# A change to a kernel

A Trainium2 kernel in raw Bass. Each change is traced through the code before it is run; then its result is given, and at the end why.

## The inputs

From the reference program:

~~~python
kernel_name = 'mk_seq_preln_d1_jaxref_r8_187753'
_drawn_inputs = setup_inputs
def setup_inputs(seed: int=0):
    np.random.seed(seed)
    _w = jnp.asarray
    def _L0_attn_setup():
        import jax, jax.numpy as jnp
        import numpy as np
        N, L, D_IN, H, HD, D_OUT = (4, 256, 128, 16, 64, 128)
        DIM = H * HD
        key = jax.random.key(seed)
        ks = jax.random.split(key, 5)
        s_in = 1.0 / np.sqrt(D_IN)
        s_d = 1.0 / np.sqrt(DIM)
        return {'data': jax.random.normal(ks[0], (N, L, D_IN), jnp.float32), 'W_qkv': jax.random.uniform(ks[1], (D_IN, 3 * DIM), jnp.float32, -s_in, s_in), 'b_qkv': jax.random.uniform(ks[2], (3 * DIM,), jnp.float32, -s_in, s_in), 'W_out': jax.random.uniform(ks[3], (DIM, D_OUT), jnp.float32, -s_d, s_d), 'b_out': jax.random.uniform(ks[4], (D_OUT,), jnp.float32, -s_d, s_d)}
    _L0_attn_in = _L0_attn_setup()
    def _L0_ffn_setup():
        import jax, jax.numpy as jnp
        import numpy as np
        E = 8
        H = 128
        M = 256
        K = 2
        SE = 1
        BSZ, SEQ = (2, 128)
        W_SCALE = 0.02
        key = jax.random.key(seed)
        ks = jax.random.split(key, 9)
        return {'x': jax.random.normal(ks[0], (BSZ, SEQ, H), jnp.float32), 'gate_w': jax.random.normal(ks[1], (E, H), jnp.float32) * W_SCALE, 'beta': jnp.zeros((E,), jnp.float32), 'gate_proj_w': jax.random.normal(ks[2], (E, H, M), jnp.float32) * W_SCALE, 'up_proj_w': jax.random.normal(ks[3], (E, H, M), jnp.float32) * W_SCALE, 'down_proj_w': jax.random.normal(ks[4], (E, M, H), jnp.float32) * W_SCALE, 'shared_gate_w': jax.random.normal(ks[5], (SE, H, M), jnp.float32) * W_SCALE, 'shared_up_w': jax.random.normal(ks[6], (SE, H, M), jnp.float32) * W_SCALE, 'shared_down_w': jax.random.normal(ks[7], (SE, M, H), jnp.float32) * W_SCALE}
    _L0_ffn_in = _L0_ffn_setup()
    _d = {'L0_attn_data': _L0_attn_in['data'], 'L0_attn_W_qkv': _L0_attn_in['W_qkv'], 'L0_attn_b_qkv': _L0_attn_in['b_qkv'], 'L0_attn_W_out': _L0_attn_in['W_out'], 'L0_attn_b_out': _L0_attn_in['b_out'], 'L0_ffn_gate_w': _L0_ffn_in['gate_w'], 'L0_ffn_beta': _L0_ffn_in['beta'], 'L0_ffn_gate_proj_w': _L0_ffn_in['gate_proj_w'], 'L0_ffn_up_proj_w': _L0_ffn_in['up_proj_w'], 'L0_ffn_down_proj_w': _L0_ffn_in['down_proj_w'], 'L0_ffn_shared_gate_w': _L0_ffn_in['shared_gate_w'], 'L0_ffn_shared_up_w': _L0_ffn_in['shared_up_w'], 'L0_ffn_shared_down_w': _L0_ffn_in['shared_down_w']}
    _x0 = _d['L0_attn_data']
    _d['L0_attn_data'] = jax.random.normal(jax.random.fold_in(jax.random.key(seed), 1), (8, 512, 128), dtype=_x0.dtype)
    del _x0
    return _d
def setup_inputs(seed=0):
    import zlib
    import numpy as np
    out = dict(_drawn_inputs(seed))
    spreads = {'L0_ffn_beta': (0.0, 0.8)}
    factors = {'L0_attn_W_qkv': 3.154,
     'L0_attn_b_out': 3.063,
     'L0_ffn_gate_w': 8.0,
     'L0_ffn_gate_proj_w': 8.0,
     'L0_ffn_up_proj_w': 8.0,
     'L0_ffn_down_proj_w': 8.0,
     'L0_ffn_shared_gate_w': 6.906,
     'L0_ffn_shared_up_w': 6.82,
     'L0_ffn_shared_down_w': 6.831}
    for name, (base, spread) in spreads.items():
        noise = np.random.default_rng([zlib.crc32(name.encode()), seed]).standard_normal(out[name].shape)
        drawn = base * np.exp(spread * noise) if base else spread * noise
        out[name] = jnp.asarray(drawn.astype(out[name].dtype))
    for name, factor in factors.items():
        out[name] = (out[name] * factor).astype(out[name].dtype)
    return out
~~~

## The kernel

This version passes the check below. Parts that the changes do not touch are left out, as marked.

~~~python
import concourse.bass as bass
from concourse import mybir
from contextlib import ExitStack
def preln_attention_moe_kernel(
    nc, x_in, w_qkv, b_qkv, w_out, b_out, gate_w, beta, gate_proj, up_proj, down_proj,
    shared_gate, shared_up, shared_down, out,
):
    fp32, fp32r, fp16, u32 = mybir.dt.float32, mybir.dt.float32r, mybir.dt.float16, mybir.dt.uint32
    ALU, ACT, AX = mybir.AluOpType, mybir.ActivationFunctionType, mybir.AxisListType
    NB, L, D = x_in.shape
    P = 128
    T = NB * L
    NT = T // P
    HD = 64
    DIM = w_out.shape[0]
    NPAIR = DIM // (2 * HD)
    KT = L // P
    NE, M = gate_w.shape[0], gate_proj.shape[2]
    MT = M // P
    EX = NE + 1
    UNITS = NB * NPAIR
    EPS = 1e-5
    SCALE = float(HD) ** -0.5
    SHIFT = 32.0
# ... lines 25 to 27 left out
    with ctx:
# ... lines 29 to 32 left out
        def bank(name, cols=512):
            return ctx.enter_context(nc.psum_tensor(name, [P, cols], fp32))
        def wait(eng, s, n):
            if not isinstance(n, int) or n > 0:
                eng.wait_ge(s, n)
# ... lines 38 to 44 left out
        QK = 2 * 2 * L
        qk = R1[:, 0:4 * QK].rearrange("p (b h s q) -> p b h s q", b=2, h=2, s=4)
        q1, q2, k1, k2 = (qk[:, :, :, j] for j in range(4))
        o = 4 * QK
        wqk = R1[:, o:o + 4096].rearrange("p (r s d) -> p r s d", r=NPAIR, s=4)
        wv_hi = R1[:, o + 4096:o + 5120]
        wv_lo = R1[:, o + 5120:o + 6144]
# ... lines 52 to 56 left out
        nat = R2[:, 0:2048].rearrange("p (s q) -> p s q", s=4)
        oT = R2[:, 2048:3072].rearrange("p (s q) -> p s q", s=2)
        r_wqk = R2[:, 3072:4096].rearrange("p (b s d) -> p b s d", b=2, s=4)
        h_sp = R2[:, :].rearrange("p (b s m q) -> p b s m q", b=2, s=2, m=MT)
        r_x = sb("r_x", [P, 2, D], fp32r)
        r_wo = sb("r_wo", [P, 2, 2, D], fp32r)
        r_b = sb("r_b", [P, 2, 2], fp32)
        VD = 2 * HD + 1
        r_v = sb("r_v", [P, KT, 2, 2, VD], fp16)
        m_row = sb("m_row", [KT, 2, P], fp32r)
        e32 = x_res[:, 0:16, :].rearrange("p (a t) d -> p a (t d)", a=2)
        o_sb = x_res[:, 16:16 + KT, :]
        prob = sb("prob", [P, 2, 2, KT, L], fp16)
        VW = 2 * KT * 2 * NPAIR
        v_all = sb("v_all", [P, VW * VD], fp16)
        v_hl = v_all[:, :].rearrange("p (t h d) -> p t h d", t=2 * KT, d=VD)
        v32 = v_all[:, :].bitcast(fp32)
        sq = prob[:, :, :, :, :].rearrange("p a b c d -> p (a b c d)").bitcast(fp32)
        mx = sb("mx", [P, 2, KT], fp32)
        rec = sb("rec", [P, KT], fp32)
        ident = sb("ident", [P, P], fp32)
# ... lines 78 to 86 left out
        banks = [bank(f"bank{i}") for i in range(2)]
        s_bank = [bank(f"scores{i}", 1024) for i in range(2)]
        o_bank, x_bank = bank("o_bank"), bank("x_bank")
# ... lines 90 to 94 left out
        s_tr, s_xh, s_xl = sem("x_transposed"), sem("x_hi"), sem("x_lo")
# ... lines 96 to 98 left out
        def layernorm(dve, base, first):
            n = base
            for g in range(4):
                a, b = g * GT, (g + 1) * GT
                if first:
                    dve.wait_ge(s_x[g], 16)
                bc = lambda t: t[:, a:b].unsqueeze(2).to_broadcast([P, GT, D])
                dve.reduce_sum(mu[:, a:b], x_res[:, a:b, :], AX.X).then_inc(s_ln, 1)
                n += 1
                dve.wait_ge(s_ln, n)
                dve.tensor_scalar(mu[:, a:b], mu[:, a:b], 1.0 / D, None, ALU.mult).then_inc(s_ln, 1)
# ... lines 110 to 113 left out
            for g in range(4):
                a, b = g * GT, (g + 1) * GT
                bc = lambda t: t[:, a:b].unsqueeze(2).to_broadcast([P, GT, D])
                dve.wait_ge(s_sq, (0 if first else 4) + g + 1)
                dve.reduce_sum(var[:, a:b], sq[:, a * D:b * D].rearrange("p (t d) -> p t d", d=D), AX.X).then_inc(s_ln, 1)
                n += 1
                dve.wait_ge(s_ln, n)
                dve.tensor_scalar(var[:, a:b], var[:, a:b], 1.0 / D, EPS, ALU.mult, ALU.add).then_inc(s_ln, 1)
                n += 1
                dve.wait_ge(s_std, (0 if first else 4) + g + 1)
# ... lines 124 to 126 left out
                dve.tensor_tensor(xn[:, a:b, :], xn[:, a:b, :], bc(rstd), ALU.mult).then_inc(s_ln, 1)
                n += 1
            return n
        LN_STEPS = 4 * 3 + 4 * 4
        def layernorm_act(act, base, first):
            for g in range(4):
                act.wait_ge(s_ln, base + 3 * (g + 1))
                act.activation(sq[:, g * GT * D:(g + 1) * GT * D],
                               yT[:, g * GT * D:(g + 1) * GT * D], ACT.Square).then_inc(s_sq, 1)
            for g in range(4):
                act.wait_ge(s_ln, base + 12 + 4 * g + 2)
                act.activation(var[:, g * GT:(g + 1) * GT], var[:, g * GT:(g + 1) * GT],
                               ACT.Sqrt).then_inc(s_std, 1)
        def transpose_pe(pe, base, done):
            for b in range(NB):
                pe.wait_ge(s_ln, base + 12 + 4 * (b // 2 + 1))
                if done + b >= 2:
                    pe.wait_ge(s_xl, done + b - 1)
                for t in range(KT):
                    last = pe.transpose(banks[b % 2][:, t * P:(t + 1) * P], xn[:, KT * b + t, :], ident[:, :])
                last.then_inc(s_tr, 1)
        def transpose_hi(act, done):
            for b in range(NB):
                act.wait_ge(s_tr, done + b + 1)
                act.activation(xT_hi[:, b * L:(b + 1) * L], banks[b % 2][:, :], ACT.Copy).then_inc(s_xh, 1)
        def transpose_lo(dve, done):
            for b in range(NB):
                dve.wait_ge(s_xh, done + b + 1)
                dve.tensor_tensor(xT_lo[:, b * L:(b + 1) * L], banks[b % 2][:, :],
                                  xT_hi[:, b * L:(b + 1) * L], ALU.subtract).then_inc(s_xl, 1)
        with nc.Block() as block:
            @block.sync
            def _(sp):
                for g in range(4):
                    sp.dma_start(x_res[:, g * GT:(g + 1) * GT, :], x_tok[:, g * GT:(g + 1) * GT, :]).then_inc(s_x[g], 16)
                sp.dma_start(raw_w, w_qkv).then_inc(s_wraw, 16)
                sp.dma_start(raw_wo, w_out.rearrange("(r p) d -> p r d", p=P)).then_inc(s_wraw, 16)
                with nc.allow_non_contiguous_dma(reason="biases by partition"):
                    for s in range(2):
                        sp.dma_start(bqk[:, :, s], b_qkv[s * DIM:(s + 1) * DIM].rearrange("(r p) -> p r", p=P)).then_inc(s_bias, 16)
                    sp.dma_start(bv[:, :], b_qkv[2 * DIM:].rearrange("(r p) -> p r", p=P)).then_inc(s_bias, 16)
                    sp.dma_start(bo[:, :], b_out.rearrange("(p o) -> p o", o=1)).then_inc(s_bias, 16)
                    sp.dma_start(gwT[:, :], gate_w.rearrange("e h -> h e")).then_inc(s_small, 16)
                    sp.dma_start(beta_b[:, :], beta.rearrange("(o e) -> o e", o=1).to_broadcast([P, NE])).then_inc(s_small, 16)
            @block.gpsimd
            def _(pool):
                pool.memset(ident[:, :], 0.0).then_inc(s_cst, 1)
                pool.wait_ge(s_cst, 1)
                pool.affine_select(out=ident[:, :], in_=ident[:, :], compare_op=ALU.not_equal, fill=1.0,
                                   base=0, pattern=[[-1, P]], channel_multiplier=1).then_inc(s_cst, 1)
                pool.wait_ge(s_wraw, 32)
                wq3 = raw_w.rearrange("p (s r d) -> p s r d", s=3, r=NPAIR)
                parts = [(wqk[:, :, 0, :], wqk[:, :, 1, :], wq3[:, 0]), (wqk[:, :, 2, :], wqk[:, :, 3, :], wq3[:, 1]),
                         (wv_hi.rearrange("p (r d) -> p r d", r=NPAIR), wv_lo.rearrange("p (r d) -> p r d", r=NPAIR), wq3[:, 2]),
                         (wo[:, :, 0, :], wo[:, :, 1, :], raw_wo)]
                for hi, lo, raw in parts:
                    pool.tensor_copy(hi, raw).then_inc(s_wsp, 1)
                for n, (hi, lo, raw) in enumerate(parts):
                    pool.wait_ge(s_wsp, n + 1)
                    pool.tensor_tensor(lo, raw, hi, ALU.subtract).then_inc(s_wsp, 1)
            @block.vector
            def _(dve):
                dve.memset(k2[HD:HD + 1].bitcast(fp32), 1.0).then_inc(s_wb, 1)
                layernorm(dve, 0, True)
                transpose_lo(dve, 0)
                dve.wait_ge(s_wb, 2)
                dve.wait_ge(s_bias, 64)
                dve.tensor_tensor(wb[:, :], x_bank[:, 0:1], bo[:, :], ALU.add).then_inc(s_cst, 1)
            @block.scalar
            def _(act):
                layernorm_act(act, 0, True)
                transpose_hi(act, 0)
            @block.tensor
            def _(pe):
                pe.wait_ge(s_cst, 2)
                transpose_pe(pe, 0, 0)
                pe.wait_ge(s_wraw, 32)
                pe.wait_ge(s_bias, 64)
                for r in range(NPAIR):
# ... lines 206 to 249 stand in the diff
            R = HD + 1
            for t in range(2):
                c = (2 * half + t) * P
                dst = s_bank[half][:, t * L:(t + 1) * L]
                pe.matmul(dst, k1[:, par, h, c:c + P], q1[:, par, h, :], start=True, stop=False)
                last = pe.matmul(dst, k2[0:R, par, h, c:c + P], q2[0:R, par, h, :], start=False, stop=True)
            last.then_inc(s_sm, 1)
        def pe_pv(pe, u, par, h, qs):
            if qs[0] == 0:
                pe.wait_ge(s_pl, 4 * u + 2 * h + 2)
                pe.wait_ge(s_lv, 16 * (u // 2 + 1))
                wait(pe, s_on, 2 * u + h)
            for q in qs:
                dst = o_bank[:, q * (HD + 1):(q + 1) * (HD + 1)]
                for t in range(KT):
                    hi = prob[:, 0, h, t, q * P:(q + 1) * P]
                    lo = prob[:, 1, h, t, q * P:(q + 1) * P]
                    v = r_v[:, t, par, h, :]
                    pe.matmul(dst, hi, v[:, 0:HD + 1], start=(t == 0), stop=False)
                    pe.matmul(dst[:, 0:HD], hi, v[:, HD + 1:], start=False, stop=False)
                    last = pe.matmul(dst, lo, v[:, 0:HD + 1], start=False, stop=(t == KT - 1))
            if qs[-1] == KT - 1:
                last.then_inc(s_pv, 1)
        def pe_ot(pe, u, before, n):
            wait(pe, before, n)
            pe.wait_ge(s_on, 2 * u + 2)
# ... lines 276 to 330 stand in the diff
            if half == 0:
                wait(act, s_pv, 2 * u + h - 1)
            act.activation(e32[:, half, :], s_bank[half][:, :], ACT.Exp, scale=SCALE)
            dst = prob[:, 0, h, 2 * half:2 * half + 2, :].rearrange("p t q -> p (t q)")
            act.activation(dst, s_bank[half][:, :], ACT.Exp, scale=SCALE).then_inc(s_exp, 1)
# ... lines 336 to 343 stand in the diff
            act.activation(oT[:, 0], x_bank[:, :], ACT.Copy).then_inc(s_oh, 1)
        def v_slot(u, c, part, eng=None):
            W = NPAIR * VD
# ... lines 347 to 353 stand in the diff
            act.activation(dst, x3, ACT.Copy).then_inc(s_vh, 1)
# ... lines 355 to 388 stand in the diff
            o3 = o_bank[:, 0:KT * (HD + 1)].rearrange("p (q d) -> p q d", d=HD + 1)
            dve.reciprocal(rec[:, :].unsqueeze(2), o3[:, :, HD:HD + 1]).then_inc(s_rec, 1)
            dve.wait_ge(s_rec, 2 * u + h + 1)
            wait(dve, s_ot, u)
            dve.tensor_tensor(o_sb[:, :, h * HD:(h + 1) * HD], o3[:, :, 0:HD],
                              rec[:, :].unsqueeze(2).to_broadcast([P, KT, HD]), ALU.mult).then_inc(s_on, 1)
        def dve_ol(dve, u):
            dve.wait_ge(s_oh, u + 1)
            wait(dve, s_y, u)
            dve.tensor_tensor(oT[:, 1], x_bank[:, :], oT[:, 0].bitcast(fp32), ALU.subtract).then_inc(s_ol, 1)
        def dve_ya(dve, u):
            n = (u // NPAIR) * L
            y = yT[:, n:n + L] if isinstance(n, int) else yT[:, bass.ds(dve.snap(n), L)]
            dve.wait_ge(s_y, u + 1)
            dve.tensor_tensor(y, x_bank[:, :], y, ALU.add).then_inc(s_ya, 1)
        def dve_vl(dve, u, c):
            src, dst = v_slot(u, c, 0, dve), v_slot(u, c, 1, dve)
# ... lines 406 to 430 stand in the diff
                    pool.wait_ge(s_exp, 4 * u + 2 * h + half + 1)
                    if half == 0:
                        wait(pool, s_pv, 2 * u + h - 1)
                    view = lambda s: prob[:, s, h, 2 * half:2 * half + 2, :].rearrange("p t q -> p (t q)")
                    pool.tensor_tensor(view(1), e32[:, half, :], view(0), ALU.subtract).then_inc(s_pl, 1)
        def move(eng, dst, src):
            if src.dtype == fp32r:
                dst, src = dst.bitcast(fp32), src.bitcast(fp32)
            return eng.dma_start(dst, src)
        def put(sp, u, par, h):
            if h == 0:
                sp.wait_ge(s_kl, u + 1)
            if not (isinstance(u, int) and u < 2):
# ... lines 444 to 452 stand in the diff
        def two(t, n):
            return t[:, n:n + 2] if isinstance(n, int) else t[:, bass.ds(n, 2)]
        def ld_wqk(sp, u):
            wait(sp, s_kl, u)
            move(sp, r_wqk, two(wqk, u % NPAIR)).then_inc(s_lw, 16)
            move(sp, r_b[:, :, :], two(bqk, u % NPAIR)).then_inc(s_lw, 16)
        def ld_wo(sp, u):
            wait(sp, s_y, u)
            move(sp, r_wo[:, :, :, :], two(wo, u % NPAIR)).then_inc(s_lo, 16)
        def ld_x(sp, u):
            wait(sp, s_v, CH + u)
            t = ((u // NPAIR + 1) % NB) * KT + (u % NPAIR) // 2
            src = xT[:, :, t * P:(t + 1) * P] if isinstance(t, int) else xT[:, :, bass.ds(t * P, P)]
            move(sp, r_x[:, :, :], src).then_inc(s_lx, 16)
        def ld_v(sp, u):
            if isinstance(u, int) and u == 0:
                sp.wait_ge(s_vl0, CH)
            wait(sp, s_pv, 2 * u)
            wait(sp, s_vl, 2 * u)
            n, r = u // NPAIR, u % NPAIR
            src = v_all[:, :].rearrange("p (b t r w) -> p b r t w", b=2, t=KT, r=NPAIR // 2)
            dst = r_v[:, :, :, :, :].rearrange("p t r h d -> p t (r h d)")
            if isinstance(u, int):
                src = src[:, n % 2, r // 2]
            else:
                src = src[:, bass.ds(n % 2, 1), bass.ds(r // 2, 1)].rearrange("p a b t w -> p (a b t) w")
            move(sp, dst, src).then_inc(s_lv, 16)
# ... lines 480 to 486 stand in the diff
                put(sp, u + 2, par, 0)
                if par == 1:
                    ld_wqk(sp, u + 3)
            if nxt:
                put_m(sp, u + 1, 1 - par, 1)
            if nxt2:
# ... lines 493 to 498 stand in the diff
            with eng.Fori(1, UNITS // 2 - 1) as i:
                step(eng, 2 * i, 0)
                step(eng, 2 * i + 1, 1)
            step(eng, UNITS - 2, 0, nxt2=False)
            step(eng, UNITS - 1, 1, nxt=False, nxt2=False)
        with nc.Block() as block:
            @block.sync
            def _(sp):
                sp.wait_ge(s_v1, 1)
                ld_wqk(sp, 0)
                for u in range(2):
                    put(sp, u, u, 0)
                    put(sp, u, u, 1)
                ld_wqk(sp, 2)
                ld_x(sp, 0)
                put_m(sp, 0, 0, 0)
                put_m(sp, 0, 0, 1)
                run_units(sp, sp_unit)
                sp.wait_ge(s_lw, 32 * (UNITS // 2 + 1))
                sp.wait_ge(s_lx, 16 * UNITS // 2)
            @block.gpsimd
            def _(pool):
                pool.memset(yT[:, :], 0.0).then_inc(s_yi, 1)
                pool.memset(v_hl[:, :, :, HD:HD + 1], 1.0).then_inc(s_v1, 1)
                run_units(pool, pool_unit)
            @block.scalar
            def _(act):
                for u in range(2):
                    act_hi(act, u, u, 0, s_q, s_qh)
                    act_hi(act, u, u, 1, s_k, s_kh)
                for c in range(CH):
                    act.wait_ge(s_v, c + 1)
                    act.activation(v_hl[:, c // 2, (c % 2) * NPAIR:(c % 2 + 1) * NPAIR, 0:HD],
                                   s_bank[c % 2][:, 0:L].rearrange("p (h d) -> p h d", d=HD), ACT.Copy).then_inc(s_vh, 1)
                act_mr(act, 0, 0)
                act_mr(act, 0, 1)
                run_units(act, act_unit)
                act_oh(act, UNITS - 1)
            @block.vector
            def _(dve):
                for u in range(2):
                    dve_lo(dve, u, u, 0, s_qh, s_ql)
                    dve_lo(dve, u, u, 1, s_kh, s_kl)
                for c in range(CH):
                    dve.wait_ge(s_vh, c + 1)
# ... lines 544 to 551 stand in the diff
                run_units(dve, dve_unit)
                dve_norm(dve, UNITS - 1, 1)
                dve_ol(dve, UNITS - 1)
                dve_ya(dve, UNITS - 1)
# ... lines 556 to 563 stand in the diff
                    t = slice((c // 2) * P, (c // 2 + 1) * P)
# ... lines 565 to 574 stand in the diff
                pe_y(pe, UNITS - 1, 1)
        s_yt, s_xr = sem("y_transposed"), sem("x_residual")
        s_lgT, s_lg8, s_lt, s_lg = sem("logitsT"), sem("logitsT_read"), sem("logits_transposed"), sem("logits_read")
        s_gws, s_rt, s_sg, s_wx, s_wxs, s_sel = (
            sem("gate_split"), sem("route_step"), sem("route_exp"), sem("expert_raw"), sem("expert_split"), sem("select"))
        RAW = 3 * M
        gsp = wo[:, 0:1, :, :].rearrange("p o s d -> p (o s) d")
        sel = wo[:, 1:5, :, :].rearrange("p r s d -> p (r s) d")
        lgT = sq[0:NE, 3072:3072 + L]
        small = sq[:, 1024:3072]
        N8 = NT * NE
        lg, zb, mask, tmp, sig, cw = (small[:, j * N8:(j + 1) * N8].rearrange("p (t e) -> p t e", e=NE) for j in range(6))
        top = small[:, 6 * N8:7 * N8].rearrange("p (t e) -> p t e", e=NE)
        idx = small[:, 7 * N8:8 * N8].bitcast(u32).rearrange("p (t e) -> p t e", e=NE)
        cwk = zb
        c4 = sb("c4", [P, KT, NE], fp32)
        iota8 = sb("iota8", [P, NE], fp32)
        selw = sq[:, 0:NE * P].rearrange("p (e m) -> p e m", e=NE)
        with nc.Block() as block:
            @block.sync
            def _(sp):
                for g in range(4):
                    sp.dma_start(x_res[:, g * GT:(g + 1) * GT, :], x_tok[:, g * GT:(g + 1) * GT, :]).then_inc(s_x[g], 16)
                for e in range(EX):
                    g, u_, d_ = ((gate_proj[e], up_proj[e], down_proj[e]) if e < NE
                                 else (shared_gate[0], shared_up[0], shared_down[0]))
                    r = v32[:, e * RAW:(e + 1) * RAW]
                    sp.dma_start(r[:, 0:M], g).then_inc(s_wx, 16)
                    sp.dma_start(r[:, M:2 * M], u_).then_inc(s_wx, 16)
                    sp.dma_start(r[:, 2 * M:3 * M].rearrange("p (m d) -> p m d", m=MT),
                                 d_.rearrange("(m p) d -> p m d", p=P)).then_inc(s_wx, 16)
            @block.gpsimd
            def _(pool):
                pool.memset(gsp.rearrange("p s d -> p (s d)").bitcast(fp32), 0.0).then_inc(s_gws, 1)
                pool.wait_ge(s_gws, 1)
                pool.wait_ge(s_small, 32)
                pool.tensor_copy(gsp[:, 0, 0:NE], gwT[:, :]).then_inc(s_gws, 1)
                pool.wait_ge(s_gws, 2)
                pool.tensor_tensor(gsp[:, 1, 0:NE], gwT[:, :], gsp[:, 0, 0:NE].bitcast(fp32), ALU.subtract).then_inc(s_gws, 1)
                pool.iota(iota8[:, :], pattern=[[1, NE]], base=0, channel_multiplier=0,
                          allow_small_or_imprecise_dtypes=True).then_inc(s_gws, 1)
                pool.wait_ge(s_wx, 48 * EX)
                for e in range(EX):
                    raw = v32[:, e * RAW:(e + 1) * RAW].rearrange("p (s d) -> p s d", s=3)
                    w = w_ex[e].rearrange("p (s k d) -> p s k d", s=3, k=2)
                    pool.tensor_copy(w[:, :, 0, :], raw).then_inc(s_wxs, 1)
                    pool.wait_ge(s_wxs, 2 * e + 1)
                    pool.tensor_tensor(w[:, :, 1, :], raw, w[:, :, 0, :].bitcast(fp32), ALU.subtract).then_inc(s_wxs, 1)
                pool.memset(cT.bitcast(fp32), 0.0).then_inc(s_sel, 1)
                pool.wait_ge(s_ln, 2 * LN_STEPS)
                pool.memset(selw, 0.0).then_inc(s_sel, 1)
                for n, base in enumerate((0, -32)):
                    pool.wait_ge(s_sel, 2 + n)
                    pool.affine_select(out=selw, in_=selw, compare_op=ALU.not_equal, fill=1.0, base=base,
                                       pattern=[[-1, NE], [0, P]], channel_multiplier=1).then_inc(s_sel, 1)
                pool.wait_ge(s_sel, 4)
                pool.tensor_copy(sel, selw).then_inc(s_sel, 1)
            @block.vector
            def _(dve):
                for b in range(NB):
                    dve.wait_ge(s_yt, b + 1)
                    dve.wait_ge(s_x[b // 2], 32)
                    xs = x_res[:, KT * b:KT * (b + 1), :].rearrange("p t d -> p (t d)")
                    dve.tensor_tensor(xs, banks[b % 2][:, :], xs, ALU.add).then_inc(s_xr, 1)
                dve.wait_ge(s_xr, NB)
                layernorm(dve, LN_STEPS, False)
                transpose_lo(dve, NB)
                for b in range(NB):
                    dve.wait_ge(s_lgT, b + 1)
                    wait(dve, s_lt, b)
                    dve.tensor_copy(lgT, o_bank[0:NE, :]).then_inc(s_lg8, 1)
                    dve.wait_ge(s_lt, b + 1)
                    dve.tensor_copy(lg[:, KT * b:KT * (b + 1), :],
                                    x_bank[:, 0:KT * NE].rearrange("p (t e) -> p t e", e=NE)).then_inc(s_lg, 1)
                n = [0]
                def step(ins):
                    ins.then_inc(s_rt, 1)
                    n[0] += 1
                    dve.wait_ge(s_rt, n[0])
                dve.wait_ge(s_lg, NB)
                dve.wait_ge(s_small, 32)
                step(dve.tensor_tensor(zb, lg, beta_b[:, :].unsqueeze(1).to_broadcast([P, NT, NE]), ALU.add))
# ... lines 657 to 667 left out
                step(dve.tensor_tensor(mask, mask, top, ALU.add))
                dve.wait_ge(s_sg, 1)
                step(dve.tensor_scalar(sig, sig, 1.0, None, ALU.add))
                step(dve.reciprocal(cw, sig))
                step(dve.tensor_tensor(cwk, cw, mask, ALU.mult))
            @block.scalar
            def _(act):
# ... lines 675 to 677 left out
                act.activation(sig, lg, ACT.Exp, scale=-1.0).then_inc(s_sg, 1)
            @block.tensor
            def _(pe):
                for b in range(NB):
                    if b >= 2:
                        pe.wait_ge(s_xr, b - 1)
                    for t in range(KT):
                        c = b * L + t * P
                        last = pe.transpose(banks[b % 2][:, t * P:(t + 1) * P], yT[:, c:c + P], ident[:, :])
# ... lines 687 to 690 left out
                for b in range(NB):
# ... lines 692 to 694 left out
                    pe.matmul(o_bank[:, :], gsp[:, 0], hi, start=True, stop=False)
                    pe.matmul(o_bank[:, :], gsp[:, 0], lo, start=False, stop=False)
                    pe.matmul(o_bank[:, :], gsp[:, 1], lo, start=False, stop=False)
                    pe.matmul(o_bank[:, :], gsp[:, 1], hi, start=False, stop=True).then_inc(s_lgT, 1)
                    pe.wait_ge(s_lg8, b + 1)
                    wait(pe, s_lg, b)
                    for t in range(KT):
                        last = pe.transpose(x_bank[:, t * NE:(t + 1) * NE], lgT[:, t * P:(t + 1) * P], ident[0:NE, 0:NE])
# ... lines 703 to 705 left out
        S = {n: sem("m_" + n) for n in names.split()}
        m = S
# ... lines 708 to 715 left out
        c_bank, y_bank, t_bank = banks[0], banks[1], o_bank
# ... lines 717 to 724 left out
        def up(pe, b, e):
# ... lines 726 to 731 left out
            for k in range(MT):
                c = slice(k * P, (k + 1) * P)
                wait(pe, m["silu"], MT * n + k - 1 if e else MT * n)
                split3(pe, g_bank[k], wg[:, 0, c], wg[:, 1, c], hi, lo).then_inc(m["g_done"], 1)
                wait(pe, m["h_done"], MT * n + k - 1 if e else MT * n)
                split3(pe, u_bank[k], wu[:, 0, c], wu[:, 1, c], hi, lo).then_inc(m["u_done"], 1)
        def down(pe, b, e):
# ... lines 739 to 744 left out
            for k in range(MT):
                first, final = e == 0 and k == 0, e == EX - 1 and k == MT - 1
                pe.matmul(y_bank[:, :], wd[:, 0, k], hs[:, 0, k], start=first, stop=False)
# ... lines 748 to 750 left out
        with nc.Block() as block:
            @block.tensor
            def _(pe):
                def block_of(pe, b):
                    wait(pe, m["c_copied"], b + 1)
                    wait(pe, m["out_done"], b)
                    for t in range(KT):
                        last = pe.transpose(t_bank[0:NE, t * P:(t + 1) * P], c4[:, t, :], ident[:, :])
# ... lines 759 to 766 left out
                    for t in range(KT):
                        last = pe.transpose(t_bank[:, t * P:(t + 1) * P], y_sb[:, t * P:(t + 1) * P], ident[:, :])
# ... lines 769 to 771 left out
            def _(act):
                def high(b, e, k):
# ... lines 774 to 776 left out
                    act.activation(h_sp[:, e % 2, 0, k], hf[:, k], ACT.Copy).then_inc(m["h_hi"], 1)
                def block_of(act, b):
                    wait(act, m["c_transposed"], b + 1)
                    wait(act, m["c_bcast"], NE * b)
                    act.activation(cT[0:NE, :], t_bank[0:NE, :], ACT.Copy).then_inc(m["c_hi"], 1)
                    for e in range(EX):
                        n = EX * b + e
                        if e < NE:
# ... lines 785 to 789 left out
                            act.activation(cb[:, e % 2], c_bank[:, :], ACT.Copy).then_inc(m["c_read"], 1)
# ... lines 791 to 804 left out
                    act.activation(y_sb, y_bank[:, :], ACT.Copy).then_inc(m["y_read"], 1)
                blocks(act, block_of)
            @block.gpsimd
            def _(pool):
                def block_of(pool, b):
                    for e in range(NE):
                        n = EX * b + e
                        wait(pool, m["c_read"], NE * b + e + 1)
                        for k in range(MT):
# ... lines 814 to 818 left out
                            pool.tensor_tensor(sc[:, k], sl[:, k], cb[:, e % 2], ALU.mult).then_inc(m["sc_done"], 1)
                blocks(pool, block_of)
            @block.vector
            def _(dve):
# ... lines 823 to 827 left out
                def block_of(dve, b):
                    wait(dve, m["c_transposed"], b)
                    dve.tensor_copy(c4[:, :, :], cwk[:, bass.ds(KT * b, KT), :]).then_inc(m["c_copied"], 1)
# ... lines 831 to 833 left out
                    for e in range(EX):
                        n = EX * b + e
                        for k in range(MT):
# ... lines 837 to 842 left out
                            src = sc if e < NE else sl
                            dve.tensor_tensor(hf[:, k], u_bank[k], src[:, k], ALU.mult).then_inc(m["h_done"], 1)
# ... lines 845 to 848 left out
                    xs = x_res[:, bass.ds(KT * b, KT), :].rearrange("p t d -> p (t d)")
                    dve.tensor_tensor(o_out[:, 0], t_bank[:, :], xs, ALU.add).then_inc(m["out_done"], 1)
                blocks(dve, block_of)
            @block.sync
            def _(sp):
                def block_of(sp, b):
                    wait(sp, m["out_done"], b + 1)
                    sp.dma_start(out_tok[:, bass.ds(KT * b, KT), :],
# ... lines 857 to 879 left out
~~~

## The check

Each version is built for the chip and then run in the instruction-level simulator with its race detector on. The run must end, and the outputs must be finite and agree with the reference within bounds. A version can fail by a data race, a semaphore race, a deadlock, NaN or inf, wrong values, a read of memory that it has not written, or a refusal by the build. The simulator fills memory that was never written with NaN and refuses most reads of bytes that still belong to an earlier tile.

## Change 1, to the kernel above

~~~diff
--- before.py
+++ after.py
@@ -206,44 +206,42 @@
                     last = pe.matmul(x_bank[:, 0:1], raw_wo[:, r, :], bv[:, r:r + 1], start=(r == 0), stop=(r == NPAIR - 1))
                 last.then_inc(s_wb, 1)
         names = ("q_done k_done v_done ot_done y_done mt_done max_mm s_mm pv_mm exp_done q_hi k_hi v_hi "
-                 "o_hi mrow q_lo k_lo v_lo o_lo maxed o_norm o_rec y_acc p_lo put m_put0 m_put1 ld_wqk ld_wo ld_x ld_v v_lo_first y_init v_ones")
+                 "o_hi mrow q_lo k_lo v_lo o_lo maxed o_norm o_rec y_acc p_lo put0 put1 m_put0 m_put1 ld_wqk ld_wo ld_x ld_v v_lo_first y_init v_ones")
         S = {n: sem(n) for n in names.split()}
         s_q, s_k, s_v, s_ot, s_y, s_mt = (S[n] for n in ("q_done", "k_done", "v_done", "ot_done", "y_done", "mt_done"))
         s_mm, s_sm, s_pv = S["max_mm"], S["s_mm"], S["pv_mm"]
         s_exp, s_qh, s_kh, s_vh, s_oh, s_mr = (S[n] for n in ("exp_done", "q_hi", "k_hi", "v_hi", "o_hi", "mrow"))
         s_ql, s_kl, s_vl, s_ol, s_mx, s_on, s_rec, s_ya = (
             S[n] for n in ("q_lo", "k_lo", "v_lo", "o_lo", "maxed", "o_norm", "o_rec", "y_acc"))
-        s_pl, s_put, s_mp = S["p_lo"], S["put"], (S["m_put0"], S["m_put1"])
+        s_pl, s_put, s_mp = S["p_lo"], (S["put0"], S["put1"]), (S["m_put0"], S["m_put1"])
         s_lw, s_lo, s_lx, s_lv = S["ld_wqk"], S["ld_wo"], S["ld_x"], S["ld_v"]
         s_yi, s_v1, s_vl0 = S["y_init"], S["v_ones"], S["v_lo_first"]
         CH = NPAIR
-        PUT = 6 * 16
+        PUT = 3 * 16
+        qv_bank, k_bank = banks
+        max_bank = ((k_bank, qv_bank, x_bank, k_bank), (x_bank, qv_bank, k_bank, k_bank))
+        mt_rows = o_bank[0:KT, 3 * P:4 * P]
         def split3(pe, out_ap, sta_hi, sta_lo, mov_hi, mov_lo):
             pe.matmul(out_ap, sta_hi, mov_hi, start=True, stop=False)
             pe.matmul(out_ap, sta_hi, mov_lo, start=False, stop=False)
             return pe.matmul(out_ap, sta_lo, mov_hi, start=False, stop=True)
-        def pe_q(pe, u, par, x_hi, x_lo):
+        def pe_q(pe, u, par, x_hi, x_lo, before, n):
+            wait(pe, before, n)
             pe.wait_ge(s_lw, 32 * (u // 2 + 1))
-            if isinstance(u, int) and u < 2:
-                wait(pe, s_kl, u)
-            else:
-                pe.wait_ge(s_mr, 2 * u - 1)
-            split3(pe, x_bank[:, :], r_wqk[:, par, 0], r_wqk[:, par, 1], x_hi, x_lo).then_inc(s_q, 1)
-        def pe_k(pe, u, par, x_hi, x_lo):
-            pe.wait_ge(s_ql, u + 1)
-            split3(pe, x_bank[:, :], r_wqk[:, par, 2], r_wqk[:, par, 3], x_hi, x_lo).then_inc(s_k, 1)
-        def pe_max(pe, u, par, h, ts):
-            if h == 0 and ts[0] == 0:
-                pe.wait_ge(s_put, PUT * (u + 1))
-            for t in ts:
-                g = 8 * u + 4 * h + t
-                wait(pe, s_mx, g - 1)
-                pe.matmul(banks[t % 2][:, :], q1[:, par, h, t * P:(t + 1) * P], k1[:, par, h, :],
-                          start=True, stop=True).then_inc(s_mm, 1)
-        def pe_mt(pe, u, h, before, n):
+            split3(pe, qv_bank[:, :], r_wqk[:, par, 0], r_wqk[:, par, 1], x_hi, x_lo).then_inc(s_q, 1)
+        def pe_k(pe, u, par, x_hi, x_lo, before, n):
             wait(pe, before, n)
+            split3(pe, k_bank[:, :], r_wqk[:, par, 2], r_wqk[:, par, 3], x_hi, x_lo).then_inc(s_k, 1)
+        def pe_max(pe, u, par, h, t, before, n):
+            if t == 0:
+                pe.wait_ge(s_put[h], PUT * (u + 1))
+            wait(pe, before, n)
+            pe.matmul(max_bank[h][t][:, :], q1[:, par, h, t * P:(t + 1) * P], k1[:, par, h, :],
+                      start=True, stop=True).then_inc(s_mm, 1)
+        def pe_mt(pe, u, h):
+            wait(pe, s_mr, 2 * u + h)
             pe.wait_ge(s_mx, 8 * u + 4 * h + 4)
-            pe.transpose(x_bank[0:KT, 0:P], mx[:, h, :], ident[:, :]).then_inc(s_mt, 1)
+            pe.transpose(mt_rows, mx[:, h, :], ident[:, :]).then_inc(s_mt, 1)
         def pe_scores(pe, u, par, h, half):
             wait(pe, s_exp, 4 * u + 2 * h + half - 1)
             pe.wait_ge(s_mp[h], 16 * (u + 1))
@@ -276,55 +274,60 @@
             for t in range(KT):
                 last = pe.transpose(x_bank[:, t * P:(t + 1) * P], o_sb[:, t, :], ident[:, :])
             last.then_inc(s_ot, 1)
-        def pe_y(pe, u, par, before=None, n=0):
+        def pe_y(pe, u, par):
             pe.wait_ge(s_ol, u + 1)
-            if before:
-                pe.wait_ge(before, n)
             pe.wait_ge(s_lo, 16 * (u // 2 + 1))
             split3(pe, x_bank[:, :], r_wo[:, par, 0], r_wo[:, par, 1], oT[:, 0], oT[:, 1]).then_inc(s_y, 1)
         def pe_v(pe, u, c, before, n):
             wait(pe, before, n)
             pe.wait_ge(s_lx, 16 * (u // 2 + 1))
             h = slice(c * L, (c + 1) * L)
-            split3(pe, x_bank[:, :], r_x[:, 0], r_x[:, 1], wv_hi[:, h], wv_lo[:, h]).then_inc(s_v, 1)
+            split3(pe, qv_bank[:, :], r_x[:, 0], r_x[:, 1], wv_hi[:, h], wv_lo[:, h]).then_inc(s_v, 1)
         def x_of(u):
             n = u // NPAIR
             if isinstance(n, int):
                 return xT_hi[:, n * L:(n + 1) * L], xT_lo[:, n * L:(n + 1) * L]
             return xT_hi[:, bass.ds(n * L, L)], xT_lo[:, bass.ds(n * L, L)]
         def pe_unit(pe, u, par, first=False, nxt=True, nxt2=True):
+            v, g = u + 1, 8 * (u + 1)
             pe_scores(pe, u, par, 0, 0)
             if nxt:
-                pe_max(pe, u + 1, 1 - par, 0, (0, 1))
+                pe_max(pe, v, 1 - par, 0, 0, s_mx, g)
+                pe_max(pe, v, 1 - par, 0, 1, *((s_mx, g) if first else (s_vl, 2 * u)))
             if not first:
                 pe_pv(pe, u - 1, 1 - par, 1, (0, 1))
             if nxt:
-                pe_max(pe, u + 1, 1 - par, 0, (2, 3))
+                pe_max(pe, v, 1 - par, 0, 2, *((s_mx, g) if first else (s_ya, u - 1)))
+                pe_max(pe, v, 1 - par, 0, 3, s_mx, g + 1)
             if not first:
                 pe_pv(pe, u - 1, 1 - par, 1, (2, 3))
-            if nxt:
-                pe_mt(pe, u + 1, 0, *((s_mr, 2) if first else (s_vl, 2 * u)))
             pe_scores(pe, u, par, 0, 1)
-            if nxt2:
-                pe_q(pe, u + 2, par, *x_of(u + 2))
-            if nxt:
-                pe_max(pe, u + 1, 1 - par, 1, (0, 1))
+            if nxt:
+                pe_mt(pe, v, 0)
+            if nxt2:
+                pe_q(pe, u + 2, par, *x_of(u + 2), s_mx, g + 2)
+            if nxt:
+                pe_max(pe, v, 1 - par, 1, 0, s_mx, g + 3)
+            if nxt2:
+                pe_k(pe, u + 2, par, *x_of(u + 2), s_mx, g + 4)
             pe_scores(pe, u, par, 1, 0)
             if nxt:
-                pe_max(pe, u + 1, 1 - par, 1, (2, 3))
-            if nxt2:
-                pe_k(pe, u + 2, par, *x_of(u + 2))
+                pe_max(pe, v, 1 - par, 1, 1, *((s_ql, u + 3) if nxt2 else (s_mx, g + 2)))
             if not first:
-                pe_ot(pe, u - 1, *((s_kl, u + 3) if nxt2 else (s_mr, 2 * u + 3) if nxt else (s_ya, u - 1)))
+                pe_ot(pe, u - 1, *((s_mx, g + 5) if nxt else (s_ya, u - 1)))
+            if nxt:
+                pe_max(pe, v, 1 - par, 1, 2, *((s_kl, u + 3) if nxt2 else (s_mx, g + 4)))
+            if nxt2:
+                pe_v(pe, u, par, s_mx, g + 6)
             pe_scores(pe, u, par, 1, 1)
             if nxt:
-                pe_mt(pe, u + 1, 1, *((s_kl, u + 3) if first else (s_ol, u)))
+                pe_max(pe, v, 1 - par, 1, 3, s_mx, g + 7)
             pe_pv(pe, u, par, 0, (0, 1))
+            if nxt:
+                pe_mt(pe, v, 1)
             if not first:
-                pe_y(pe, u - 1, 1 - par, *((s_mr, 2 * u + 4) if nxt else ()))
+                pe_y(pe, u - 1, 1 - par)
             pe_pv(pe, u, par, 0, (2, 3))
-            if nxt2:
-                pe_v(pe, u, par, *((s_mr, 2 * u + 4) if first else (s_ya, u)))
         def act_exp(act, u, h, half):
             act.wait_ge(s_sm, 4 * u + 2 * h + half + 1)
             wait(act, s_pl, 4 * u + 2 * h + half - 1)
@@ -336,8 +339,9 @@
         def act_hi(act, u, par, s, done, own):
             act.wait_ge(done, u + 1)
             if s == 0:
-                wait(act, s_put, PUT * u)
-            act.activation(nat[:, 2 * s], x_bank[:, :], ACT.Identity, bias=r_b[:, par, s:s + 1]).then_inc(own, 1)
+                for h in range(2):
+                    wait(act, s_put[h], PUT * u)
+            act.activation(nat[:, 2 * s], banks[s][:, :], ACT.Identity, bias=r_b[:, par, s:s + 1]).then_inc(own, 1)
         def act_oh(act, u):
             act.wait_ge(s_ot, u + 1)
             wait(act, s_y, u)
@@ -347,7 +351,7 @@
             at = 2 * W * (((u // NPAIR + 1) % 2) * KT + (u % NPAIR) // 2) + c * W
             rows = v_all[:, at:at + W] if isinstance(u, int) else v_all[:, bass.ds(eng.snap(at), W)]
             return rows.rearrange("p (h d) -> p h d", d=VD)[:, :, slice(0, HD) if part == 0 else slice(HD + 1, VD)]
-        x3 = x_bank[:, :].rearrange("p (h d) -> p h d", d=HD)
+        x3 = qv_bank[:, :].rearrange("p (h d) -> p h d", d=HD)
         def act_vh(act, u, c):
             dst = v_slot(u, c, 0, act)
             act.wait_ge(s_v, CH + u + 1)
@@ -355,34 +359,32 @@
         def act_mr(act, u, h):
             act.wait_ge(s_mt, 2 * u + h + 1)
             wait(act, s_mp[h], 16 * u)
-            act.activation(m_row[:, h, :], x_bank[0:KT, 0:P], ACT.Copy, bias=SHIFT, scale=-1.0).then_inc(s_mr, 1)
+            act.activation(m_row[:, h, :], mt_rows, ACT.Copy, bias=SHIFT, scale=-1.0).then_inc(s_mr, 1)
         def act_unit(act, u, par, first=False, nxt=True, nxt2=True):
             act_exp(act, u, 0, 0)
-            if not first and nxt:
-                act_vh(act, u - 1, 1 - par)
+            act_exp(act, u, 0, 1)
             if nxt:
                 act_mr(act, u + 1, 0)
-            act_exp(act, u, 0, 1)
             if nxt2:
                 act_hi(act, u + 2, par, 0, s_q, s_qh)
+                act_hi(act, u + 2, par, 1, s_k, s_kh)
             act_exp(act, u, 1, 0)
-            if nxt2:
-                act_hi(act, u + 2, par, 1, s_k, s_kh)
             if not first:
                 act_oh(act, u - 1)
+            if nxt2:
+                act_vh(act, u, par)
             act_exp(act, u, 1, 1)
             if nxt:
                 act_mr(act, u + 1, 1)
         def dve_lo(dve, u, par, s, hi_done, own):
             dve.wait_ge(hi_done, u + 1)
-            dve.scalar_tensor_tensor(out=nat[:, 2 * s + 1], in0=x_bank[:, :], scalar=r_b[:, par, s:s + 1],
+            dve.scalar_tensor_tensor(out=nat[:, 2 * s + 1], in0=banks[s][:, :], scalar=r_b[:, par, s:s + 1],
                                      in1=nat[:, 2 * s].bitcast(fp32), op0=ALU.add, op1=ALU.subtract).then_inc(own, 1)
-        def dve_max(dve, u, h, ts):
-            if ts[0] == 0:
+        def dve_max(dve, u, h, t):
+            if t == 0:
                 wait(dve, s_mt, 2 * u + h - 1)
-            for t in ts:
-                dve.wait_ge(s_mm, 8 * u + 4 * h + t + 1)
-                dve.reduce_max(mx[:, h, t:t + 1], banks[t % 2][:, :], AX.X).then_inc(s_mx, 1)
+            dve.wait_ge(s_mm, 8 * u + 4 * h + t + 1)
+            dve.reduce_max(mx[:, h, t:t + 1], max_bank[h][t][:, :], AX.X).then_inc(s_mx, 1)
         def dve_norm(dve, u, h):
             dve.wait_ge(s_pv, 2 * u + h + 1)
             wait(dve, s_on, 2 * u + h)
@@ -406,25 +408,31 @@
             dve.wait_ge(s_vh, CH + u + 1)
             dve.tensor_tensor(dst, x3, src, ALU.subtract).then_inc(s_vl, 2)
         def dve_unit(dve, u, par, first=False, nxt=True, nxt2=True):
-            if nxt:
-                dve_max(dve, u + 1, 0, (0, 1))
-            if not first and nxt:
-                dve_vl(dve, u - 1, 1 - par)
-            if nxt:
-                dve_max(dve, u + 1, 0, (2, 3))
+            v = u + 1
+            if nxt:
+                for t in range(KT):
+                    dve_max(dve, v, 0, t)
             if not first:
                 dve_norm(dve, u - 1, 1)
+            if nxt:
+                dve_max(dve, v, 1, 0)
             if nxt2:
                 dve_lo(dve, u + 2, par, 0, s_qh, s_ql)
             if nxt:
-                dve_max(dve, u + 1, 1, (0, 1))
-                dve_max(dve, u + 1, 1, (2, 3))
+                dve_max(dve, v, 1, 1)
             if nxt2:
                 dve_lo(dve, u + 2, par, 1, s_kh, s_kl)
+            if nxt:
+                dve_max(dve, v, 1, 2)
             if not first:
                 dve_ol(dve, u - 1)
+            if nxt2:
+                dve_vl(dve, u, par)
+            if nxt:
+                dve_max(dve, v, 1, 3)
+            dve_norm(dve, u, 0)
+            if not first:
                 dve_ya(dve, u - 1)
-            dve_norm(dve, u, 0)
         def pool_unit(pool, u, par, first=False, nxt=True, nxt2=True):
             for h in range(2):
                 for half in range(2):
@@ -444,9 +452,9 @@
                 sp.wait_ge(s_sm, 4 * (u - 2) + 2 * h + 2)
             A, B = slice(0, HD), slice(HD, P)
             src = (A, B)[h]
-            move(sp, qk[A, par, h, 0:3], nat[src, 0:3]).then_inc(s_put, 16)
-            move(sp, qk[B, par, h, 0:4:2], nat[src, 0:4:3]).then_inc(s_put, 16)
-            move(sp, k2[A, par, h], nat[src, 2]).then_inc(s_put, 16)
+            move(sp, qk[A, par, h, 0:3], nat[src, 0:3]).then_inc(s_put[h], 16)
+            move(sp, qk[B, par, h, 0:4:2], nat[src, 0:4:3]).then_inc(s_put[h], 16)
+            move(sp, k2[A, par, h], nat[src, 2]).then_inc(s_put[h], 16)
         def put_m(sp, u, par, h):
             sp.wait_ge(s_mr, 2 * u + h + 1)
             move(sp, q2[HD:HD + 1, par, h, :], m_row[:, h, :]).then_inc(s_mp[h], 16)
@@ -480,7 +488,6 @@
         def sp_unit(sp, u, par, first=False, nxt=True, nxt2=True):
             if par == 0:
                 ld_v(sp, u)
-                ld_wo(sp, u)
             if nxt:
                 put_m(sp, u + 1, 1 - par, 0)
             if nxt2:
@@ -493,6 +500,8 @@
                 put(sp, u + 2, par, 1)
                 if par == 1:
                     ld_x(sp, u + 1)
+            if par == 0:
+                ld_wo(sp, u)
         def run_units(eng, step):
             step(eng, 0, 0, first=True)
             step(eng, 1, 1)
@@ -544,8 +553,9 @@
                     h = slice((c % 2) * NPAIR, (c % 2 + 1) * NPAIR)
                     dve.tensor_tensor(v_hl[:, c // 2, h, HD + 1:], s_bank[c % 2][:, 0:L].rearrange("p (h d) -> p h d", d=HD),
                                       v_hl[:, c // 2, h, 0:HD], ALU.subtract).then_inc(s_vl0, 1)
-                dve_max(dve, 0, 0, range(KT))
-                dve_max(dve, 0, 1, range(KT))
+                for h in range(2):
+                    for t in range(KT):
+                        dve_max(dve, 0, h, t)
                 dve.wait_ge(s_yi, 1)
                 dve.tensor_scalar(yT[:, :], yT[:, :], wb[:, 0:1], None, ALU.add).then_inc(s_yi, 1)
                 dve.wait_ge(s_yi, 2)
@@ -556,8 +566,8 @@
             @block.tensor
             def _(pe):
                 for u in range(2):
-                    pe_q(pe, u, u, *x_of(u))
-                    pe_k(pe, u, u, *x_of(u))
+                    pe_q(pe, u, u, *x_of(u), s_ql, u)
+                    pe_k(pe, u, u, *x_of(u), s_kl, u)
                 for c in range(CH):
                     if c >= 2:
                         pe.wait_ge(s_vl0, c - 1)
@@ -565,10 +575,12 @@
                     h = slice((c % 2) * L, (c % 2 + 1) * L)
                     split3(pe, s_bank[c % 2][:, 0:L], xT_hi[:, t], xT_lo[:, t], wv_hi[:, h], wv_lo[:, h]).then_inc(s_v, 1)
                 pe.wait_ge(s_vl0, CH)
-                pe_max(pe, 0, 0, 0, range(KT))
-                pe_max(pe, 0, 0, 1, range(KT))
-                pe_mt(pe, 0, 0, s_kl, 2)
-                pe_mt(pe, 0, 1, s_mr, 1)
+                for t, before in enumerate(((s_kl, 2), (s_ql, 2), (s_kl, 0), (s_mx, 1))):
+                    pe_max(pe, 0, 0, 0, t, *before)
+                for t, n in enumerate((3, 2, 4, 7)):
+                    pe_max(pe, 0, 0, 1, t, s_mx, n)
+                pe_mt(pe, 0, 0)
+                pe_mt(pe, 0, 1)
                 run_units(pe, pe_unit)
                 pe_pv(pe, UNITS - 1, 1, 1, range(KT))
                 pe_ot(pe, UNITS - 1, s_ya, UNITS - 1)
~~~

### Trace

1. Hunks, with NB=8, L=512, NPAIR=8, KT=4, UNITS=64, CH=8.
- `s_put` splits into `put0`/`put1`, PUT=48. q goes to `qv_bank`=banks[0], k to `k_bank`=banks[1]. Max matmuls rotate over `max_bank`. The max transpose goes to `mt_rows = o_bank[0:KT, 384:512]`.
- `pe_y` loses `before`. `pe_v` writes `qv_bank`. `pe_unit` is reordered.
- `act_hi`, `x3`, `act_mr`, `dve_lo`, `dve_max` follow the new banks. `act_unit` and `dve_unit` are reordered, with vh/vl of unit u now inside unit u.
- `put` increments `s_put[h]`. `ld_wo` moves to the end of `sp_unit`. The prologues are adapted.

2. `s_put[h]`: three DMAs × 16 = 48 per unit and head, matching PUT. Can `s_put[h] >= 48(u+1)` be met by DMAs of unit u+1? `put(u+1, ., 0)` waits `s_kl >= u+2`, which follows `act_hi(u+1, s=0)`, and that waits `s_put[h] >= PUT*(u+1)` for both h. Batches do not mix.

3. `mt_rows` shares `o_bank` with PV. PV writes columns q·65..q·65+65, so 0..259, and `mt_rows` is columns 384..511. The bytes are disjoint. The bank is the same, and partitions 0..3 lie in quadrant 0, which PV writes and `dve_norm` reads. The Trainium skill, PSUM — Partial Sum Buffer, states that two different engines on one bank × quadrant collide even at disjoint columns, reads against reads included. So each `act_mr` read and each `pe_mt` write needs an order against PV and norm.

4. Second transpose of unit 0, `pe_mt(pe, 1, 1)`. PE order: `pe_pv(0, 0, 0, (0,1))`, `pe_mt(1,1)`, no `pe_y` (first), `pe_pv(0, 0, 0, (2,3))`.
- `pe_mt` increments `s_mt` to 4: two in the prologue, then mt(1,0) and mt(1,1).
- `act_mr(act, 1, 1)` waits `s_mt >= 2+1+1 = 4` and `s_mp[1] >= 16`, then reads `mt_rows` in `o_bank`.
- `pe_pv` with `qs[0] == 2` skips all its waits and writes `o_bank[:, 130:260]` on 128 partitions, 24 matmuls.
- Does anything hold these matmuls until `s_mr` reaches 4? No wait stands between `pe_mt` and them. Does anything hold ACT until they end? `act_mr` has no wait on `s_pv`, and the preceding `act_exp(0,1,1)` has half=1, so its `s_pv` wait is skipped.
- ACT is already past `act_exp(0,1,1)`, because PV(0,1) waited `s_pl >= 2` only and ACT runs exp(0,1,1) after `s_sm >= 4`. It reaches `act_mr` around the same time. A ScalarE read and TensorE writes of one bank × quadrant are unordered.

5. Middle unit, u=10. Between `pe_mt(11,1)` and `pe_pv(10,.,0,(2,3))` stands `pe_y(9)`, waiting `s_ol >= 10` and `s_lo >= 80`. The old wait `(s_mr, 2 * u + 4)` went with `before`. `s_ol=10` follows `act_oh(9)`, which is before `act_mr(11,1)` in ACT's order, so it gives no order. The conflict of step 4 repeats in every unit with nxt, up to u=62.

6. First transpose, `pe_mt(v,0)` in unit u≥1, against `dve_norm(u-1, 1)`.
- `pe_mt(v,0)` waits `s_mr >= 2v` and `s_mx >= 8v+4`, then writes `o_bank`.
- DVE does the four maxes (`s_mx` = 8v+4), then `dve_norm(u-1,1)`, which reads `o3` in `o_bank` after `s_pv >= 2u`.
- Both follow the four maxes, and PE has no `s_on` wait that covers this norm before the transpose. A PE write meets a DVE read in quadrant 0.
- `act_mr(v,0)` then reads the bank, also with no order against that norm. First met in unit 1.

7. Does the transpose spoil an open accumulation? Groups q=0,1 close with `stop` before `pe_mt(v,1)`, and q=2 opens with `start=(t == 0)`. Clearing the bits leaves data intact, so values would survive. `mt_rows` reuse is closed by `wait(pe, s_mr, 2 * u + h)`. In the prologue mt(0,1) waits `s_mr >= 1`. The first PV, in unit 0, comes after scores that wait `s_mp[1] >= 16`, which follows `act_mr(0,1)`. mr(1,0) (`s_mr`=3) is before exp(0,1,0) on ACT. PV(0,0,(0,1)) waits only `s_pl >= 2`, but `pe_k(2)`, then max(1,1,2) waits `s_kl >= 3`, which follows `act_hi`, issued after mr(1,0) on ACT's FIFO. That pair has a chain, so step 4 is the first open pair.

8. `k_bank` per unit (g=8v): max(0,0) waits `s_mx >= g`, the read of the previous (1,3). max(0,3) waits g+1, `pe_k` waits g+4, max(1,2) waits `s_kl >= u+3`, max(1,3) waits g+7. Each writer waits for the last reader.

9. `qv_bank`: max(0,1) waits `s_vl >= 2u`, and vl(u-1) brings it to 2u. `pe_q` waits g+2, max(1,1) waits `s_ql >= u+3`, `pe_v` waits g+6. ACT and DVE reads are chained by `s_qh`/`s_vh`. At u=62 vl(61) gives 124 = 2u, met, and max(1,1) waits g+2.

10. `x_bank`: max(0,2) waits `s_ya >= u-1`, and ya(u-2) ends DVE's unit u-1 with that count. max(1,0) waits g+3, `pe_ot` waits g+5, `pe_y` waits `s_ol`. At u=63 `pe_ot(62)` waits `s_ya >= 62` = ya(61). The prologue's max(0,0,2) has `(s_kl, 0)`, no wait, and the last reader `wb` is in the earlier block and ahead of `dve_lo` on DVE.

11. Deadlock? In unit u DVE's norm(u-1,1) needs PV(2,3), which follows max(0,3), whose g+1 comes earlier on DVE. `act_oh` needs ot, needing g+5, which is before `dve_lo(q)`. `dve_ol` follows max(1,2), which PE issues after ot with `s_kl` from `dve_lo(k)` earlier on DVE. `act_vh` needs `pe_v` (g+6), then exp(1,1). DVE's vl precedes max(1,3), and PE's max(1,3) waits only g+7. `ld_wo(u)` waits `s_y >= u`, from `pe_y(u-1)` late in PE unit u, which needs `s_lo` from `ld_wo(u-2)`. `pe_y(u)` needs it one unit later. No cycle appears in the printed lines.

12. `v_all` slot writes by `act_vh(u)` now come one unit earlier. At u=8 the slot is (1+1)%2=0, batch 0's half, last read by `ld_v(6)`. PE's PV(6) waited `s_lv >= 64` long before `pe_v(8)`. `ld_v(8)` reads half 1 after `s_vl >= 16`, covering vl(7). `act_hi(k)` overwriting `nat[:, 2]` follows `act_hi(q)` with both `s_put` waits. The two whole-line gaps in `sp_unit` do not decide anything here.

13. Weighing. The bank rotation, counts and DMA waits close. What stays open is `o_bank`: among others, the ScalarE read in `act_mr(1,1)` against PV(2,3) writes in unit 0, then the transpose against `dve_norm` from unit 1. No semaphore orders these pairs on any schedule. The bytes are disjoint, so values alone would likely be right, and the doubt is whether the detector judges by bank. The forecast is a PSUM bank conflict on `o_bank`, reported as a data race in unit 0.

Verdict before the run: it fails with a data race (chance of passing: 25 in 100).

### Result

The version failed with a data race.

~~~text
PsumBankConflict: PSUM bank conflict (core 0): Activation READ(o_bank) and the earlier PE WRITE(o_bank) both use PSUM bank 6, partitions 0-31, and nothing orders them: the earlier instruction is PE instruction #169 and engine Activation is only synchronized with PE instructions through #145.
Prior Instruction I-1503 :  PE Matmult out=[dt.float32@o_bank_set+195:[[512, 128], [1, 65]]] in=[dt.float16@r_v_set+1548:[[2064, 128], [1, 65]], dt.float16@prob_set+6016:[[8192, 128], [1, 128]]] start_tensor_calc=False stop_tensor_calc=True tile_size=(128, 128) tile_position=(0, 0)  update:S[pv_mm]++1
Current Instruction I-646 : ACT Activation wait:S[m_put1]>=16 out=[dt.float32r@m_row_set+128:[[256, 4], [1, 128]]] in=[dt.float32@o_bank_set+384:[[512, 4], [1, 128]], 32, -1, 0] func=ActivationFunctionType.Copy  update:S[mrow]++1
~~~

## Trying a fix

Step 4 found it: I-646, waiting `S[m_put1]>=16`, is `act_mr(act, 1, 1)`; PE #169 (I-1503, `o_bank` column 195) ends PV(2,3) of unit 0. Steps 5 and 6 name its repeats; at u=62, PV(0,1) likewise lacks order against `act_mr(63, 0)`. PE must wait on `s_mr` and `s_on`.

~~~diff
--- before.py
+++ after.py
@@ -241,4 +241,5 @@
         def pe_mt(pe, u, h):
             wait(pe, s_mr, 2 * u + h)
+            wait(pe, s_on, 2 * u - 2)
             pe.wait_ge(s_mx, 8 * u + 4 * h + 4)
             pe.transpose(mt_rows, mx[:, h, :], ident[:, :]).then_inc(s_mt, 1)
@@ -323,4 +324,6 @@
             if nxt:
                 pe_max(pe, v, 1 - par, 1, 3, s_mx, g + 7)
+            if nxt:
+                pe.wait_ge(s_mr, 2 * v + 1)
             pe_pv(pe, u, par, 0, (0, 1))
             if nxt:
@@ -328,4 +331,6 @@
             if not first:
                 pe_y(pe, u - 1, 1 - par)
+            if nxt:
+                pe.wait_ge(s_mr, 2 * v + 2)
             pe_pv(pe, u, par, 0, (2, 3))
         def act_exp(act, u, h, half):
~~~

Each transpose now follows the last `dve_norm`, and each PV half follows the `act_mr` read before it; `s_pv` and `s_mt` carry that order to DVE and ACT. No new cycle appears: norm(u-1,1) needs only earlier PE work, and `act_mr(v, 1)` needs scores(1,1), `pe_v` and the previous `put_m`, all issued earlier. The counts match through u=62. A fault hidden elsewhere in the reordering remains the main risk, so a pass is likely. Chance of passing: 82 in 100.

The patched version passed the check.

The pass agrees with the cause and the forecast in the simulator; the patched version was not run on a chip. It is a cure that keeps the bank rotation and gives up the overlap of PV(2,3) with `act_mr(v, 1)` and of the first transpose with `dve_norm(u-1, 1)`. No hunk was tested alone. The wait for `2 * v + 1` adds order at u=62 only. Step 6 names another pair on `o_bank`, a transpose against `dve_norm`, and not a repeat of the reported one. "needs only earlier PE work" is false: `dve_norm` also waits `s_on` and `s_rec`, which DVE raises itself earlier in its own order, so no cycle follows.

## Why change 1 failed

The Trainium skill, PSUM — Partial Sum Buffer, gives the rule: two different engines that access one bank × quadrant at the same time collide, even at disjoint columns. On a chip an overlap raises `PSUM_COLLISION` and can corrupt the read (not run). Before the change the transpose went to `x_bank`, guarded by waits on `s_mr`, so only PV and `dve_norm` used `o_bank` during attention.

The trace in hindsight. Steps 3 and 4 decided it and named the reported pair.

Step 4, "ACT is already past `act_exp(0,1,1)`", does not follow: `s_pl >= 2` covers only the exps of head 0, and the transpose's `s_mx >= 16` places ACT only past `act_vh` of unit 0. Steps 4 and 7 also give `s_pl >= 2` as the only wait of PV(0,1), but the same branch of `pe_pv` waits `s_lv >= 16` too. The finding depends on neither.

Step 7, "That pair has a chain", holds for unit 0. The chain runs through `s_kl`, and at u=62, without nxt2, max(1,2) waits `s_mx` instead, so the pair is open there.

Step 12, "two whole-line gaps in `sp_unit`": there are none, `sp_unit` is printed whole in the kernel above.

Step 13, "values alone would likely be right": by the PSUM page, colliding reads mostly return wrong data on a chip.

The result settles the open doubt: the detector judges by bank and quadrant. Step 6's pair holds by the code, but no run reported it: the first run stopped earlier, and the patched version orders it.

To carry over. When a change parks a small PSUM result in spare columns of a bank already in use, list every engine's access to that bank × quadrant and find the semaphore wait, or the chain of waits, that orders each cross-engine pair, including the later part of a split matmul loop that skips its waits and the last units, where a wait that carried the order may be swapped for another.
